# A change to a kernel

A Trainium2 kernel in raw Bass. Each change is traced through the code before it is run; then its result is given, and at the end why.

## The inputs

The reference program's inputs, by name, type and shape:

~~~text
x: float32 [4, 256, 256]
fside_BxSxS_0: float32 [4, 256, 256]
cond_512: float32 [4, 64]
L0_cond_w: float32 [256]
L0_cond_u: float32 [256]
L0_attn_w_qkv: float32 [256, 8192]
L0_attn_w_z: float32 [256, 4096]
L0_attn_w_b: float32 [256, 32]
L0_attn_w_a: float32 [256, 32]
L0_attn_conv_w: float32 [8192, 4]
L0_attn_dt_bias: float32 [32]
L0_attn_a_log: float32 [32]
L0_attn_norm_w: float32 [128]
L0_attn_w_out: float32 [4096, 256]
L0_cond2_w: float32 [256]
L0_cond2_u: float32 [256]
L0_ffn_gate_w: float32 [64, 256]
L0_ffn_gate_bias: float32 [64]
L0_ffn_w1: float32 [64, 64, 256]
L0_ffn_w2: float32 [64, 256, 64]
L0_ffn_shared_up: float32 [256, 256]
L0_ffn_shared_down: float32 [256, 256]
L1_cond_w: float32 [256]
L1_cond_u: float32 [256]
L1_attn_W_in: float32 [1024, 256]
L1_attn_conv_w: float32 [512, 512]
L1_attn_W_x: float32 [160, 512]
L1_attn_W_dt: float32 [512, 128]
L1_attn_b_dt: float32 [512]
L1_attn_D: float32 [512]
L1_attn_W_out: float32 [256, 512]
L1_cond2_w: float32 [256]
L1_cond2_u: float32 [256]
L1_ffn_w_router: float32 [256, 8]
L1_ffn_w_fc: float32 [8, 256, 256]
L1_ffn_w_proj: float32 [8, 256, 256]
~~~

## The kernel

This version passes the check below. Parts that the changes do not touch are left out, as marked.

~~~python
from collections import Counter
from contextlib import ExitStack
from math import log
import concourse.bass as bass
from concourse import mybir
ALU = mybir.AluOpType
ACT = mybir.ActivationFunctionType
F32 = mybir.dt.float32
BF16 = mybir.dt.bfloat16
AX_X = mybir.AxisListType.X
ds = bass.ds
P = 128
B, T, C = 4, 256, 256
CT = C // P
NT = B * T
TT = NT // P
HALF = 512
NH = NT // HALF
NGATES = 4
NKH, NVH, HD = 16, 32, 128
# ... lines 21 to 23 left out
KS = 4
PAIRS = GV * B
SB = 32
CAP = 30.0
# ... lines 28 to 31 left out
class Chain:
    def __init__(self, eng, sem, base=0):
        self.eng, self.sem, self.base, self.n = eng, sem, base, 0
    def __call__(self, ins):
        self.need(self.issue(ins))
    def issue(self, ins):
        self.n += 1
        ins.then_inc(self.sem, 1)
        return self.n
    def need(self, n):
        self.eng.wait_ge(self.sem, self.base + n)
class Uses:
    def __init__(self, base):
        self.base, self.n = base, Counter()
    def take(self, bank):
        n = self.base(bank) + self.n[bank]
        self.n[bank] += 1
        return n
def halves(h):
# ... lines 51 to 60 stand in the diff
    cond = sb("cond", [P, B, 64])
# ... lines 62 to 162 stand in the diff
    mask32 = sb("mask32", [P, P])
    pre, mag, e, l, sp_, g = (sb(n, [P, TT, NVH]) for n in ("pre", "mag", "e", "l", "soft", "g"))
    g3 = sb("g3", [P, TT, 3, NVH])
    grow = sb("grow", [96, NT])
    hi, mid = sb("hi", [96, NT], BF16), sb("mid", [96, NT], BF16)
    decay_in = sem("decay_in")
    ba_full, beta_read, e_ready, l_ready, ga_ready = (
# ... lines 170 to 184 stand in the diff
            for c in range(CT):
                last = pe.matmul(ba[:, tt, :], rT[:, c, tt * P:(tt + 1) * P], wba[:, c, :],
                                 start=(c == 0), stop=(c == CT - 1))
        last.then_inc(ba_full, 1)
        pe.wait_ge(g3_ready, 1)
        for tt in range(TT):
            last = pe.matmul(banks[1][:, tt * NVH:(tt + 1) * NVH], cum[:, tt % 2, :], g[:, tt, :],
                             start=True, stop=True)
        last.then_inc(cols_full, 1)
        for tt in range(TT):
            last = pe.matmul(banks[2 + tt // 4][0:96, tt % 4 * P:(tt % 4 + 1) * P],
# ... lines 196 to 202 stand in the diff
        act.activation(beta[:], ba[:, :, 0:NVH], ACT.Sigmoid).then_inc(beta_read, 1)
        act.activation(ga[:], alog[:], ACT.Exp).then_inc(ga_ready, 1)
        act.wait_ge(mag_ready, 1)
# ... lines 206 to 240 stand in the diff
def bank_plans():
    return dict(
        q_norm=[6, 7] * GK, k_norm=[6, 7], v_turn=[2, 3, 4, 5] * (GV * NH // 4),
        gram=[2, 3, 0, 1] * (GK * B // 2), decay=[4, 5] * (PAIRS // 2),
        project=[0, 1, 6, 7] * (HF // 4) + [0, 1] * ((NF * NH - HF) // 2), gate=[0, 1, 6, 7] * (GV * NH // 4),
        merge=[2, 3, 4, 5] * 2, solve=[2, 3, 4, 5] * 7,
# ... lines 247 to 253 left out
def delta_phase(nc, ctx, a, env, keep):
    sem, banks, xT, rT, ones, cols = (env[k] for k in ("sem", "banks", "xT", "rT", "ones", "cols"))
    EPS, LNHD = cols[:, 0:1], cols[:, 1:2]
    diag_dram, inv_dram = env["diag_dram"], env["inv_dram"]
    beta, neg_g, rows, eye3, mask, identb = (
        keep[k] for k in ("beta", "neg_g", "rows", "eye3", "mask", "identb"))
    ident = env["ident"]
    def sb(name, shape, dt=F32):
        return ctx.enter_context(nc.sbuf_tensor(name, shape, dt))
# ... lines 263 to 274 left out
    dec = sb("dec", [P, 2, 3 * P])
# ... lines 276 to 284 left out
    bank_full = [sem(f"bank_full{b}") for b in range(8)]
    bank_free = [sem(f"bank_free{b}") for b in range(8)]
    wf_in, wz_in, wo_in, small_in, diag_out, diag_in, inv_out, inv_in = (
        sem(n) for n in ("wf_in", "wz_in", "wo_in", "small_in", "diag_out", "diag_in", "inv_out", "inv_in"))
    conv0_ready, conv_ready, feat_ready, sq_ready, rs_ready, u_ready, dec_ready, act_step = (
        sem(n) for n in ("conv0_ready", "conv_ready", "feat_ready", "sq_ready", "rs_ready", "u_ready",
                         "dec_ready", "gdn_act_step"))
    taps_ready, q_ready, sel_ready, m_ready, inv_ready, og_ready, dve_step = (
        sem(n) for n in ("taps_ready", "q_ready", "sel_ready", "m_ready", "inv_ready",
                         "og_ready", "gdn_dve_step"))
    p64_ready, gated, t64_zero = (sem(n) for n in ("p64_ready", "gated", "t64_zero"))
    pe_passed = sem("pe_passed")
# ... lines 297 to 303 left out
    def sync(sp):
        def load_features(g):
            sp.dma_start(wf[:], a["wf"][ds(g, 1), :, :, :, :].rearrange("o p c f n -> (o p) c f n")).then_inc(wf_in, 16)
# ... lines 307 to 309 left out
        def group(g, first, last):
            sp.wait_ge(sel_ready, g + 1)
            sp.dma_start(wz[:], a["wz"][ds(g, 1), :, :, :, :].rearrange("o p c f n -> (o p) c f n")).then_inc(wz_in, 16)
# ... lines 313 to 330 left out
            sp.dma_start(wo[:], a["wo"][ds(g, 1), :, :, :].rearrange("o p v n -> (o p) v n")).then_inc(wo_in, 16)
        groups(sp, group)
    def tensor(pe):
# ... lines 334 to 345 left out
        def mean(uses, plan, n, slot, squares):
            b = bank(uses, plan, n)
            pe.wait_ge(sq_ready, squares)
            pe.matmul(banks[b][:], ones[:], sq[:, slot, :], start=True, stop=True).then_inc(bank_full[b], 1)
# ... lines 350 to 366 left out
        def group(g, first, last_group):
# ... lines 368 to 412 left out
            for v in range(GV):
                b = bank(uses, "merge", v)
                pe.sem_inc(pe_passed, 1)
# ... lines 416 to 424 left out
            for v in range(GV):
                b = bank(uses, "merge", GV + v)
                pe.sem_inc(pe_passed, 1)
# ... lines 428 to 434 left out
            lo, hi = slice(0, 64), slice(64, 128)
            squares = g * 16 + 8
            for step, (t, part) in enumerate(SOLVE):
                m = (m0, m1)[t]
                for v in range(GV):
                    b = bank(uses, "solve", step * GV + v)
                    pe.sem_inc(pe_passed, 1)
# ... lines 442 to 478 left out
        pe.wait_ge(env["consts_in"], 16)
        pe.wait_ge(env["consts_set"], 3)
        for b in range(8):
            pe.sem_inc(bank_free[b], 1)
# ... lines 483 to 490 left out
    def scalar(act):
        ACT_STEPS = GK * NH + NU
        def own_tap(g, n, uses, first=False):
# ... lines 494 to 499 left out
            act.activation(conv[:, n % 8, :], banks[b][:], ACT.Copy,
                           scale=taps[:, n // NH, KS - 1:KS]).then_inc(conv0_ready, 1)
# ... lines 502 to 513 left out
        def root(uses, plan, n, step):
            b = PLANS[plan][n]
            act.wait_ge(bank_full[b], uses.take(b) + 1)
            scale, bias = (1.0 / HD, 0.0) if plan == "rms" else (1.0, LNHD)
            act.activation(rs[:, n % 3, :], banks[b][:], ACT.Ln, scale=scale, bias=EPS).then_inc(act_step, 1)
            act.wait_ge(act_step, step + n + 1)
            act.sem_inc(bank_free[b], 1)
            act.activation(rs[:, n % 3, :], rs[:, n % 3, :], ACT.Exp, scale=-0.5, bias=bias).then_inc(rs_ready, 1)
# ... lines 522 to 530 left out
        def root_k(uses, kh):
# ... lines 532 to 536 left out
            act.activation(iu[:, kh, :], lk[:, kh, :], ACT.Exp, scale=0.5).then_inc(u_ready, 1)
        def group(g, first, last_group):
# ... lines 539 to 543 left out
            def free_gram(n):
                if n % 2:
                    for b in PLANS["gram"][n - 1:n + 1]:
                        act.sem_inc(bank_free[b], 1)
# ... lines 548 to 636 left out
    def vector(dve):
        def take_taps(g, step):
            step(dve.tensor_copy(taps[:], taps_all[:, ds(g, 1), :, :].rearrange("p o f k -> p (o f) k")))
            dve.sem_inc(taps_ready, 1)
        def tap(g, uses, step, n, k):
# ... lines 642 to 651 left out
            else:
                ins.then_inc(conv_ready, 1)
                dve.wait_ge(conv_ready, g * NF * NH + n + 1)
                dve.sem_inc(bank_free[b], 1)
                uses.take(b)
        def add_output(n, uses):
# ... lines 658 to 660 left out
            dve.tensor_tensor(xT[:, c, halves(h)], xT[:, c, halves(h)], banks[b][:],
                              ALU.add).then_inc(bank_free[b], 1)
        def scale_q(g, n, uses):
# ... lines 664 to 666 left out
            dve.tensor_tensor(q, q, rs[:, n % 3, :], ALU.mult).then_inc(q_ready, 1)
        def group(g, first, last_group):
# ... lines 669 to 678 left out
            dve.sem_inc(sel_ready, 1)
# ... lines 680 to 683 left out
            for n in range(GK * B):
                kh, s = n // B, n % B
                b0, b1 = full("gram", 2 * n), full("gram", 2 * n + 1)
                for r in range(2):
                    uses.take(PLANS["decay"][2 * n + r])
                    dve.wait_ge(dec_ready, g * PAIRS + 2 * n + r + 1)
                    dve.sem_inc(bank_free[PLANS["decay"][2 * n + r]], 1)
# ... lines 691 to 731 left out
            dve.sem_inc(inv_ready, 1)
# ... lines 733 to 735 left out
            for n in range(NU):
                v, h = n // NH, n % NH
                b = full("v_turn", n)
                dve.tensor_tensor(z[:, v, 4 * h:4 * h + 4, :], banks[b][:].rearrange("p (t d) -> p t d", t=4),
                                  iu[:, v // 2, 4 * h:4 * h + 4].unsqueeze(2).to_broadcast([P, 4, HD]),
                                  ALU.mult).then_inc(bank_free[b], 1)
# ... lines 742 to 745 left out
            for k, (t, part) in enumerate(SOLVE):
# ... lines 747 to 749 left out
                for v in range(GV):
                    if part in ("low", "high"):
                        uses.take(PLANS["solve"][k * GV + v])
                    else:
                        b = full("solve", k * GV + v)
                        r = slice(0, 128) if part == "cross" else slice(64, 128)
                        dve.tensor_tensor(z[r, v, t::2, :], z[r, v, t::2, :],
                                          banks[b][r, :].rearrange("p (s d) -> p s d", s=B),
                                          ALU.subtract).then_inc(bank_free[b], 1)
# ... lines 759 to 779 left out
        step = Chain(dve, dve_step)
# ... lines 781 to 792 left out
    def gpsimd(pool):
        pool.memset(t64[:], 0.0).then_inc(t64_zero, 1)
        def group(g):
            for n in range(GV * NH):
                out = zs[:, n // NH, halves(n % NH)]
                pool.wait_ge(og_ready, g * GV * NH + n + 1)
                pool.sem_inc(bank_free[PLANS["mix"][n]], 1)
                pool.tensor_tensor(out, out, rs[:, n % 3, :], ALU.mult).then_inc(gated, 1)
# ... lines 801 to 806 stand in the diff
    E, TOP = ((64, 6), (8, 2))[which]
# ... lines 808 to 820 stand in the diff
    rw = sb("rw", [P, CT, E])
    bias = sb("bias", [P, E])
    sc, sb_ = sb("scores", [P, TT, E]), sb("biased", [P, TT, E])
    pad = 8 - TOP
    masked, marked = sb("masked", [P, TT, E + pad]), sb("marked", [P, TT, E + pad])
    top = sb("top", [P, TT, 8])
    w, total = sb("weights", [P, TT, E]), sb("total", [P, TT])
    wT = sb("weights_t", [E, NT])
    row1 = sb("row1", [1, HALF])
    if which == 0:
# ... lines 831 to 834 left out
    hr, h2, hw = (sb(n, [P, 4, HALF]) for n in ("relu", "relu2", "weighted"))
    gate_in, small_in, chunk_done = (named(n) for n in ("gate_in", "small_in", "chunk_done"))
    chunk_in = [named(f"chunk_in{slot}") for slot in range(2)]
    sig_ready, r_ready, logits_full, scores_ready, sub_ready, exp_ready = (
        named(n) for n in ("sig_ready", "r_ready", "logits_full", "scores_ready", "sub_ready", "exp_ready"))
    w_ready, wT_full, wT_ready, dve_step, row_ready = (
# ... lines 841 to 848 stand in the diff
        def load(c, slot):
            sp.dma_start(chunk[:, slot, :, :],
                         a[pre + "chunks"][ds(c, 1), :, :, :].rearrange("o p k n -> (o p) k n")).then_inc(chunk_in[slot], 16)
            sp.dma_start(spread[:, slot, :],
# ... lines 853 to 858 stand in the diff
                load(k * 2 + slot, slot)
        if NC % 2:
            sp.wait_ge(chunk_done, NC - 2)
            load(NC - 1, 0)
    def gpsimd(pool):
        pool.memset(row1[:], 1.0).then_inc(row_ready, 1)
        def unit(n, slot):
            pool.wait_ge(relu_done, n + 1)
            pool.tensor_tensor(h2[:, slot, :], hr[:, slot, :], hr[:, slot, :], ALU.mult).then_inc(square_done, 1)
        with pool.Fori(0, NC) as k:
            for u in range(4):
                unit(k * 4 + u, u)
    def scalar(act):
        act.activation(sig[:], xT[:], ACT.Sigmoid).then_inc(sig_ready, 1)
        act.wait_ge(logits_full, 1)
        src = banks[0][:, 0:TT * E].rearrange("p (t e) -> p t e", t=TT)
        if which == 0:
            act.activation(sc[:], src, ACT.Sigmoid).then_inc(scores_ready, 1)
        else:
            act.wait_ge(sub_ready, 1)
            act.activation(sc[:], sb_[:], ACT.Exp).then_inc(exp_ready, 1)
# ... lines 880 to 893 stand in the diff
            step(dve.tensor_tensor(sb_[:], sc[:], bias[:].unsqueeze(1).to_broadcast([P, TT, E]), ALU.add))
            for tt in range(TT):
                for g in range(EG):
                    last = dve.max(best2[:, tt, g, :], sb_[:, tt, g * 8:g * 8 + 8])
            step(last)
            dve.memset(gs[:, :, EG:], SENTINEL)
            step(dve.tensor_tensor(gs[:, :, 0:EG], best2[:, :, :, 0], best2[:, :, :, 1], ALU.add))
# ... lines 901 to 937 left out
        if which == 0:
            step(dve.tensor_scalar(total[:], total[:], 1e-20, None, ALU.add))
        step(dve.reciprocal(total[:], total[:]))
        if which == 0:
            step(dve.tensor_scalar(total[:], total[:], RSF, None, ALU.mult))
        dve.tensor_tensor(w[:], w[:], total[:].unsqueeze(2).to_broadcast([P, TT, E]), ALU.mult).then_inc(w_ready, 1)
        dve.wait_ge(wT_full, 1)
        dve.tensor_copy(wT[:, 0:HALF], banks[2][0:E, :])
        dve.tensor_copy(wT[:, HALF:], banks[3][0:E, :]).then_inc(wT_ready, 1)
        def unit(n, slot):
            dve.wait_ge(spread_full, n + 1)
# ... lines 949 to 957 stand in the diff
                dve.tensor_tensor(xT[:, c, halves(h)], xT[:, c, halves(h)], banks[4 + 2 * c + h][:], ALU.add)
    def tensor(pe):
        pe.wait_ge(r_ready, 1)
        pe.wait_ge(small_in, 16 * (2 - which))
        for tt in range(TT):
            for c in range(CT):
                last = pe.matmul(banks[0][:, tt * E:(tt + 1) * E], rT[:, c, tt * P:(tt + 1) * P], rw[:, c, :],
# ... lines 965 to 1001 left out
        with pe.Fori(1, NC // 2) as k:
            turn(k * 2, 0, k)
            turn(k * 2 + 1, 1, k)
        if NC % 2:
            turn(NC - 1, 0, NC // 2, shared=which == 0)
        for u in (2, 3):
            second(NC * 4 - 4 + u, u, (NC - 1) % 2, stop=True)
    return dict(sync=sync, tensor=tensor, scalar=scalar, vector=vector, gpsimd=gpsimd)
def mixer_phase(nc, ctx, a, env):
    sem, banks, xT, rT = (env[k] for k in ("sem", "banks", "xT", "rT"))
# ... lines 1012 to 1027 stand in the diff
        sp.dma_start(D[:], a["mixer_d"]).then_inc(wout_in, 16)
    def tensor(pe):
        def unit(n, w, x, kt, m):
            h = n % NH
            for c in range(kt):
                last = pe.matmul(banks[n % 8][:], w[:, c, m * P:(m + 1) * P], x[:, c, halves(h)],
                                 start=(c == 0), stop=(c == kt - 1))
            last.then_inc(unit_full, 1)
        pe.wait_ge(win_in, 16)
        pe.wait_ge(r_ready, 1)
        for n in range(NU):
            unit(n, win, rT, CT, n // NH)
        for n in range(NU, 2 * NU):
            pe.wait_ge(dve_done, n - 7)
            unit(n, win, rT, CT, n // NH)
        pe.wait_ge(wconv_in, 16)
        for n in range(2 * NU, 3 * NU):
            pe.wait_ge(silu_done, n - 15)
            unit(n, wconv, xs, NI, (n - 2 * NU) // NH)
        pe.wait_ge(wout_in, 32)
        pe.wait_ge(dve_done, 2 * NU)
        for n in range(3 * NU, 3 * NU + CT * NH):
            unit(n, wout, y, NI, (n - 3 * NU) // NH)
    def scalar(act):
        act.activation(sig[:], xT[:], ACT.Sigmoid).then_inc(sig_ready, 1)
        for n in range(NU):
# ... lines 1054 to 1062 stand in the diff
        dve.wait_ge(wout_in, 32)
        dve.wait_ge(silu_done, NU)
        for n in range(NU):
            dve.wait_ge(unit_full, 2 * NU + n + 1)
            m = n // NH
            dve.scalar_tensor_tensor(y[:, m, halves(n % NH)], banks[n % 8][:], D[:, m:m + 1],
                                     zs[:, m, halves(n % NH)], ALU.mult, ALU.mult).then_inc(dve_done, 1)
        for n in range(CT * NH):
            dve.wait_ge(unit_full, 3 * NU + n + 1)
            out = xT[:, n // NH, halves(n % NH)]
            dve.tensor_tensor(out, out, banks[n % 8][:], ALU.add)
    def gpsimd(pool):
        pass
    return dict(sync=sync, tensor=tensor, scalar=scalar, vector=vector, gpsimd=gpsimd)
def layers_kernel(nc, a, out):
    with ExitStack() as ctx:
        def sem(name):
            return ctx.enter_context(nc.semaphore(name))
        def sb(name, shape, dt=F32):
            return ctx.enter_context(nc.sbuf_tensor(name, shape, dt))
        env = dict(sem=sem)
# ... lines 1084 to 1105 stand in the diff
            parts.append(mixer_phase(nc, mem, a, env))
        with ExitStack() as mem:
            parts.append(moe_phase(nc, mem, a, env, 1))
        def run(eng, name):
            for n, part in enumerate(parts):
                part[name](eng)
                eng.drain().then_inc(phase_end, 1)
                eng.wait_ge(phase_end, 5 * (n + 1))
        block = ctx.enter_context(nc.Block())
        @block.sync
        def _(sp):
            run(sp, "sync")
            sp.dma_start(out.rearrange("(c p) n -> p c n", p=P), env["xT"][:]).then_inc(out_done, 16)
# ... lines 1119 to 1131 left out
def laid_out(inputs):
# ... lines 1133 to 1151 left out
    d = {
# ... lines 1153 to 1173 left out
        "ident": np.eye(P, dtype=f4), "eye3": np.tile(np.eye(NVH, dtype=f4), (3, 1)),
# ... lines 1175 to 1192 left out
~~~

## The check

Each version is built for the chip and then run in the instruction-level simulator with its race detector on. The run must end, and the outputs must be finite and agree with the reference within bounds. A version can fail by a data race, a semaphore race, a deadlock, NaN or inf, wrong values, a read of memory that it has not written, or a refusal by the build. The simulator fills memory that was never written with NaN and refuses most reads of bytes that still belong to an earlier tile.

## Change 1, to the kernel above

~~~diff
--- before.py
+++ after.py
@@ -51,10 +51,12 @@
     return slice(h * HALF, (h + 1) * HALF)
 def by_seq(ap, nb=B):
     return ap.rearrange("p (b t) -> p b t", b=nb)
-def gates_phase(nc, ctx, a, env):
+def front_phase(nc, ctx, a, env, keep):
     xT, rT, ident, ones, cols = env["xT"], env["rT"], env["ident"], env["ones"], env["cols"]
     gate_dram, sem = env["gate_dram"], env["sem"]
     consts_in, consts_set = env["consts_in"], env["consts_set"]
+    NG0 = 2
+    NK = NG0 * CT
     def sb(name, shape, dt=F32):
         return ctx.enter_context(nc.sbuf_tensor(name, shape, dt))
     f = sb("side", [P, CT, NT])
@@ -62,101 +64,16 @@
     wu = sb("wu", [P, 2 * NGATES, CT])
     tsum, tf = sb("tsum", [P, B]), sb("tf", [P, B])
     thalf, tout = sb("thalf", [P, B]), sb("tout", [P, B])
-    ew, dw = sb("ew", [P, NGATES, CT]), sb("dw", [P, NGATES, CT])
-    decay = sb("decay", [P, NGATES, CT, B])
+    ew, dw = sb("ew", [P, NG0, CT]), sb("dw", [P, NG0, CT])
+    decay = sb("decay", [P, NG0, CT, B])
     ek, ekv, fm = sb("ek", [P, CT, NT]), sb("ekv", [P, CT, NT]), sb("fm", [P, CT, NT])
     nf, df, nb, db = (sb(n, [P, NT]) for n in ("fwd_num", "fwd_den", "bwd_num", "bwd_den"))
-    uk, euk = sb("uk", [P, 2, NT]), sb("euk", [P, 2, NT])
-    gate = sb("gate", [P, 2, CT, NT])
+    euk, eukv = sb("euk", [P, NK, NT]), sb("eukv", [P, 2, NT])
+    gate = sb("gate", [P, NG0, CT, NT])
     sig = sb("sig", [P, CT, NT])
-    side_in, gate_out = sem("side_in"), [sem(f"gate_out{i}") for i in range(NGATES)]
-    tsum_ready, fm_ready, uk_ready, gate_ready = (
-        sem(n) for n in ("tsum_ready", "fm_ready", "uk_ready", "gate_ready"))
-    tf_ready, ew_ready, dw_ready, ek_ready, euk_ready = (
-        sem(n) for n in ("tf_ready", "ew_ready", "dw_ready", "ek_ready", "euk_ready"))
-    dve_step = sem("gates_dve_step")
-    def sync(sp):
-        sp.dma_start(f[:], a["fT"].rearrange("(c p) n -> p c n", p=P)).then_inc(side_in, 16)
-        sp.dma_start(cond[:], a["cond"].partition_broadcast(P)).then_inc(side_in, 16)
-        sp.dma_start(wu[:], a["wu"]).then_inc(side_in, 16)
-        sp.dma_start(xT[:], a["xT"].rearrange("(c p) n -> p c n", p=P)).then_inc(side_in, 16)
-        sp.dma_start(ident[:], a["ident"]).then_inc(consts_in, 16)
-        for i in range(1, NGATES):
-            sp.wait_ge(gate_ready, i + 1)
-            sp.dma_start(gate_dram[i], gate[:, i % 2, :, :]).then_inc(gate_out[i], 16)
-        for i in range(1, NGATES):
-            sp.wait_ge(gate_out[i], 16)
-    def gpsimd(pool):
-        pool.memset(ones[:], 1.0).then_inc(consts_set, 1)
-        pool.memset(cols[:, 0:1], 1e-6).then_inc(consts_set, 1)
-        pool.memset(cols[:, 1:2], -0.5 * log(HD)).then_inc(consts_set, 1)
-    def scalar(act):
-        act.wait_ge(side_in, 64)
-        act.wait_ge(tsum_ready, 1)
-        act.activation(tf[:], tsum[:], ACT.Sigmoid).then_inc(tf_ready, 1)
-        act.activation(sig[:], xT[:], ACT.Sigmoid)
-        act.activation(ew[:], wu[:, 0:NGATES, :], ACT.Exp).then_inc(ew_ready, 1)
-        act.wait_ge(ew_ready, 1)
-        act.activation(dw[:], ew[:], ACT.Exp, scale=-1.0).then_inc(dw_ready, 1)
-        act.wait_ge(fm_ready, 1)
-        act.activation(ek[:], fm[:], ACT.Exp).then_inc(ek_ready, 1)
-        for k in range(NGATES * CT):
-            act.wait_ge(uk_ready, k + 1)
-            act.activation(euk[:, k % 2, :], uk[:, k % 2, :], ACT.Exp).then_inc(euk_ready, 1)
-    def vector(dve):
-        step = Chain(dve, dve_step)
-        dve.wait_ge(side_in, 64)
-        dve.reduce_sum(tsum[:], cond[:], AX_X).then_inc(tsum_ready, 1)
-        dve.tensor_scalar(fm[:], f[:], CAP, None, ALU.min).then_inc(fm_ready, 1)
-        dve.wait_ge(tf_ready, 1)
-        step(dve.tensor_scalar(tout[:], tf[:], 0.2, 0.8, ALU.mult, ALU.add))
-        step(dve.tensor_scalar(thalf[:], tf[:], 0.5, 0.5, ALU.mult, ALU.add))
-        dve.wait_ge(dw_ready, 1)
-        for i in range(NGATES):
-            for c in range(CT):
-                step(dve.tensor_scalar(decay[:, i, c, :], thalf[:], dw[:, i, c:c + 1], None, ALU.mult))
-        dve.wait_ge(ek_ready, 1)
-        step(dve.tensor_tensor(ekv[:], ek[:], f[:], ALU.mult))
-        for i in range(NGATES):
-            for c in range(CT):
-                k = i * CT + c
-                dve.tensor_scalar(uk[:, k % 2, :], f[:, c, :], wu[:, NGATES + i, c:c + 1], CAP,
-                                  ALU.add, ALU.min).then_inc(uk_ready, 1)
-                for b in range(B):
-                    s = slice(b * T, (b + 1) * T)
-                    dec = decay[:, i, c, b:b + 1].to_broadcast([P, T])
-                    for to, of, way in ((nf, ekv, 1), (df, ek, 1), (nb, ekv, -1), (db, ek, -1)):
-                        last = dve.tensor_tensor_scan(to[:, s][:, ::way], dec, of[:, c, s][:, ::way],
-                                                      0.0, ALU.mult, ALU.add)
-                step(last)
-                step(dve.tensor_tensor(nf[:], nf[:], nb[:], ALU.add))
-                step(dve.tensor_tensor(df[:], df[:], db[:], ALU.add))
-                step(dve.tensor_tensor(nf[:], nf[:], ekv[:, c, :], ALU.subtract))
-                step(dve.tensor_tensor(df[:], df[:], ek[:, c, :], ALU.subtract))
-                dve.wait_ge(euk_ready, k + 1)
-                step(dve.tensor_tensor(nb[:], euk[:, k % 2, :], f[:, c, :], ALU.mult))
-                step(dve.tensor_tensor(df[:], df[:], euk[:, k % 2, :], ALU.add))
-                step(dve.tensor_tensor(nf[:], nf[:], nb[:], ALU.add))
-                step(dve.tensor_scalar(df[:], df[:], 1e-8, None, ALU.max))
-                step(dve.reciprocal(df[:], df[:]))
-                step(dve.tensor_tensor(nf[:], nf[:], df[:], ALU.mult))
-                if i == 3 and c == 0:
-                    dve.wait_ge(gate_out[1], 16)
-                step(dve.tensor_tensor(by_seq(gate[:, i % 2, c, :]), by_seq(nf[:]),
-                                       tout[:].unsqueeze(2).to_broadcast([P, B, T]), ALU.mult))
-            dve.sem_inc(gate_ready, 1)
-            if i == 0:
-                dve.wait_ge(euk_ready, 1)
-                step(dve.tensor_tensor(rT[:], sig[:], gate[:, 0, :, :], ALU.mult))
-    def tensor(pe):
-        pe.wait_ge(consts_in, 16)
-    return dict(sync=sync, tensor=tensor, scalar=scalar, vector=vector, gpsimd=gpsimd)
-def decay_phase(nc, ctx, a, env, keep):
-    sem, banks, rT = env["sem"], env["banks"], env["rT"]
     beta, neg_g, rows, eye3, mask, identb = (
         keep[k] for k in ("beta", "neg_g", "rows", "eye3", "mask", "identb"))
-    def sb(name, shape, dt=F32):
-        return ctx.enter_context(nc.sbuf_tensor(name, shape, dt))
+    banks = env["banks"]
     wba = sb("wba", [P, CT, 2 * NVH])
     dtb, alog, ga = sb("dtb", [P, NVH]), sb("alog", [P, NVH]), sb("ga", [P, NVH])
     cum = sb("cum", [P, 2, P])
@@ -170,15 +87,14 @@
         sem(n) for n in ("ba_full", "beta_read", "e_ready", "l_ready", "ga_ready"))
     mag_ready, g3_ready, cols_full, rows_full = (
         sem(n) for n in ("mag_ready", "g3_ready", "cols_full", "rows_full"))
-    dve_step = sem("decay_dve_step")
-    def sync(sp):
+    def load_decay(sp):
         sp.dma_start(wba[:], a["wba"].rearrange("(c p) n -> p c n", p=P)).then_inc(decay_in, 16)
         sp.dma_start(dtb[:], a["dt_bias"].partition_broadcast(P)).then_inc(decay_in, 16)
         sp.dma_start(alog[:], a["a_log"].partition_broadcast(P)).then_inc(decay_in, 16)
         sp.dma_start(cum[:], a["cum"]).then_inc(decay_in, 16)
         sp.dma_start(mask32[:], a["mask"]).then_inc(decay_in, 16)
         sp.dma_start(eye3[:], a["eye3"]).then_inc(decay_in, 16)
-    def tensor(pe):
+    def decay_tensor(pe):
         pe.wait_ge(decay_in, 96)
         ba = banks[0][:].rearrange("p (t n) -> p t n", t=TT)
         for tt in range(TT):
@@ -196,7 +112,7 @@
                              g3[:, tt, :, :].rearrange("p a h -> p (a h)"), cum[:, tt % 2, :],
                              start=True, stop=True)
         last.then_inc(rows_full, 1)
-    def scalar(act):
+    def decay_scalar(act):
         act.wait_ge(decay_in, 96)
         act.wait_ge(ba_full, 1)
         ba = banks[0][:].rearrange("p (t n) -> p t n", t=TT)
@@ -206,35 +122,139 @@
         act.activation(e[:], mag[:], ACT.Exp, scale=-1.0).then_inc(e_ready, 1)
         act.wait_ge(e_ready, 1)
         act.activation(l[:], e[:], ACT.Ln, bias=1.0).then_inc(l_ready, 1)
+    def decay_vector(dve, step):
+        def early():
+            dve.wait_ge(decay_in, 96)
+            dve.tensor_copy(mask[:], mask32[:])
+            dve.tensor_copy(identb[:], env["ident"][:])
+            dve.wait_ge(beta_read, 1)
+            ba = banks[0][:].rearrange("p (t n) -> p t n", t=TT)
+            step(dve.tensor_tensor(pre[:], ba[:, :, NVH:], dtb[:].unsqueeze(1).to_broadcast([P, TT, NVH]), ALU.add))
+            dve.scalar_tensor_tensor(mag[:], pre[:], -1.0, pre[:], ALU.mult, ALU.max).then_inc(mag_ready, 1)
+        def middle():
+            dve.wait_ge(l_ready, 1)
+            step(dve.scalar_tensor_tensor(sp_[:], pre[:], 0.0, l[:], ALU.max, ALU.add))
+            dve.wait_ge(ga_ready, 1)
+            step(dve.scalar_tensor_tensor(g[:], sp_[:], -1.0, ga[:].unsqueeze(1).to_broadcast([P, TT, NVH]),
+                                          ALU.mult, ALU.mult))
+            dve.tensor_copy(g3[:], g[:].unsqueeze(2).to_broadcast([P, TT, 3, NVH])).then_inc(g3_ready, 1)
+        def late():
+            dve.wait_ge(cols_full, 1)
+            dve.tensor_scalar(neg_g[:], banks[1][:, 0:TT * NVH].rearrange("p (t n) -> p t n", t=TT), -1.0, None, ALU.mult)
+            dve.wait_ge(rows_full, 1)
+            dve.tensor_copy(grow[:, 0:HALF], banks[2][0:96, :])
+            step(dve.tensor_copy(grow[:, HALF:], banks[3][0:96, :]))
+            step(dve.tensor_copy(hi[:], grow[:]))
+            step(dve.tensor_tensor(grow[:], grow[:], hi[:], ALU.subtract))
+            step(dve.tensor_copy(mid[:], grow[:]))
+            step(dve.tensor_tensor(grow[:], grow[:], mid[:], ALU.subtract))
+            dve.tensor_copy(rows[0:32, :], hi[0:32, :])
+            dve.tensor_copy(rows[32:64, :], mid[32:64, :])
+            step(dve.tensor_copy(rows[64:96, :], grow[64:96, :]))
+        return early, middle, late
+    side_in, gate_out, gate_ready = (sem(n) for n in ("side_in", "gate_out", "gate_ready"))
+    tsum_ready, fm_ready, uk_ready, own_ready, own_used = (
+        sem(n) for n in ("tsum_ready", "fm_ready", "uk_ready", "own_ready", "own_used"))
+    tf_ready, dw_ready, ew_ready, ek_ready, euk_ready, r_ready = (
+        sem(n) for n in ("tf_ready", "dw_ready", "ew_ready", "ek_ready", "euk_ready", "r_ready"))
+    dve_step, pool_step = sem("front_dve_step"), sem("front_pool_step")
+    def sync(sp):
+        sp.dma_start(f[:], a["fT"].rearrange("(c p) n -> p c n", p=P)).then_inc(side_in, 16)
+        sp.dma_start(cond[:], a["cond"].partition_broadcast(P)).then_inc(side_in, 16)
+        sp.dma_start(wu[:], a["wu"]).then_inc(side_in, 16)
+        sp.dma_start(xT[:], a["xT"].rearrange("(c p) n -> p c n", p=P)).then_inc(side_in, 16)
+        sp.dma_start(ident[:], a["ident"]).then_inc(consts_in, 16)
+        load_decay(sp)
+        sp.wait_ge(gate_ready, 1)
+        sp.dma_start(gate_dram[:, :, :], gate[:, 1, :, :]).then_inc(gate_out, 16)
+        sp.wait_ge(gate_out, 16)
+    def gpsimd(pool):
+        pool.memset(ones[:], 1.0).then_inc(consts_set, 1)
+        pool.memset(cols[:, 0:1], 1e-6).then_inc(consts_set, 1)
+        pool.memset(cols[:, 1:2], -0.5 * log(HD)).then_inc(consts_set, 1)
+        pool.wait_ge(side_in, 80)
+        for k in range(NK):
+            i, c = k // CT, k % CT
+            pool.tensor_scalar(euk[:, k, :], f[:, c, :], wu[:, NGATES + i, c:c + 1], CAP,
+                               ALU.add, ALU.min).then_inc(uk_ready, 1)
+        pool.wait_ge(ek_ready, 1)
+        for k in range(NK):
+            own = euk[:, k, :]
+            pool.wait_ge(euk_ready, k + 1)
+            pool.tensor_tensor(own, own, ek[:, k % CT, :], ALU.subtract).then_inc(pool_step, 1)
+            pool.wait_ge(pool_step, k + 1)
+            if k >= 2:
+                pool.wait_ge(own_used, k - 1)
+            pool.tensor_tensor(eukv[:, k % 2, :], own, f[:, k % CT, :], ALU.mult).then_inc(own_ready, 1)
+    def scalar(act):
+        act.wait_ge(side_in, 80)
+        act.wait_ge(fm_ready, 1)
+        act.activation(ek[:], fm[:], ACT.Exp).then_inc(ek_ready, 1)
+        act.activation(ew[:], wu[:, 0:NG0, :], ACT.Exp).then_inc(ew_ready, 1)
+        act.wait_ge(ew_ready, 1)
+        act.activation(dw[:], ew[:], ACT.Exp, scale=-1.0).then_inc(dw_ready, 1)
+        for k in range(NK):
+            act.wait_ge(uk_ready, k + 1)
+            act.activation(euk[:, k, :], euk[:, k, :], ACT.Exp).then_inc(euk_ready, 1)
+            if k == 0:
+                act.wait_ge(tsum_ready, 1)
+                act.activation(tf[:], tsum[:], ACT.Sigmoid)
+                act.activation(sig[:], xT[:], ACT.Sigmoid).then_inc(tf_ready, 1)
+        decay_scalar(act)
     def vector(dve):
         step = Chain(dve, dve_step)
-        dve.wait_ge(decay_in, 96)
-        dve.tensor_copy(mask[:], mask32[:])
-        dve.tensor_copy(identb[:], env["ident"][:])
-        dve.wait_ge(beta_read, 1)
-        ba = banks[0][:].rearrange("p (t n) -> p t n", t=TT)
-        step(dve.tensor_tensor(pre[:], ba[:, :, NVH:], dtb[:].unsqueeze(1).to_broadcast([P, TT, NVH]), ALU.add))
-        dve.scalar_tensor_tensor(mag[:], pre[:], -1.0, pre[:], ALU.mult, ALU.max).then_inc(mag_ready, 1)
-        dve.wait_ge(l_ready, 1)
-        step(dve.scalar_tensor_tensor(sp_[:], pre[:], 0.0, l[:], ALU.max, ALU.add))
-        dve.wait_ge(ga_ready, 1)
-        step(dve.scalar_tensor_tensor(g[:], sp_[:], -1.0, ga[:].unsqueeze(1).to_broadcast([P, TT, NVH]),
-                                      ALU.mult, ALU.mult))
-        dve.tensor_copy(g3[:], g[:].unsqueeze(2).to_broadcast([P, TT, 3, NVH])).then_inc(g3_ready, 1)
-        dve.wait_ge(cols_full, 1)
-        dve.tensor_scalar(neg_g[:], banks[1][:, 0:TT * NVH].rearrange("p (t n) -> p t n", t=TT), -1.0, None, ALU.mult)
-        dve.wait_ge(rows_full, 1)
-        dve.tensor_copy(grow[:, 0:HALF], banks[2][0:96, :])
-        step(dve.tensor_copy(grow[:, HALF:], banks[3][0:96, :]))
-        step(dve.tensor_copy(hi[:], grow[:]))
-        step(dve.tensor_tensor(grow[:], grow[:], hi[:], ALU.subtract))
-        step(dve.tensor_copy(mid[:], grow[:]))
-        step(dve.tensor_tensor(grow[:], grow[:], mid[:], ALU.subtract))
-        dve.tensor_copy(rows[0:32, :], hi[0:32, :])
-        dve.tensor_copy(rows[32:64, :], mid[32:64, :])
-        step(dve.tensor_copy(rows[64:96, :], grow[64:96, :]))
-    def gpsimd(pool):
-        pass
+        dve.wait_ge(side_in, 80)
+        dve.tensor_scalar(fm[:], f[:], CAP, None, ALU.min).then_inc(fm_ready, 1)
+        dve.reduce_sum(tsum[:], cond[:], AX_X).then_inc(tsum_ready, 1)
+        dve.wait_ge(ek_ready, 1)
+        step(dve.tensor_tensor(ekv[:], ek[:], f[:], ALU.mult))
+        dve.wait_ge(dw_ready, 1)
+        dve.wait_ge(tf_ready, 1)
+        step(dve.tensor_scalar(tout[:], tf[:], 0.2, 0.8, ALU.mult, ALU.add))
+        step(dve.tensor_scalar(thalf[:], tf[:], 0.5, 0.5, ALU.mult, ALU.add))
+        for i in range(NG0):
+            for c in range(CT):
+                step(dve.tensor_scalar(decay[:, i, c, :], thalf[:], dw[:, i, c:c + 1], None, ALU.mult))
+        def scans(k):
+            i, c = k // CT, k % CT
+            for b in range(B):
+                s = slice(b * T, (b + 1) * T)
+                dec = decay[:, i, c, b:b + 1].to_broadcast([P, T])
+                for to, of, way in ((nf, ekv, 1), (df, ek, 1), (nb, ekv, -1), (db, ek, -1)):
+                    last = dve.tensor_tensor_scan(to[:, s][:, ::way], dec, of[:, c, s][:, ::way],
+                                                  0.0, ALU.mult, ALU.add)
+            step(last)
+        def combine(k):
+            i, c = k // CT, k % CT
+            dve.tensor_tensor(nf[:], nf[:], nb[:], ALU.add)
+            step(dve.tensor_tensor(df[:], df[:], db[:], ALU.add))
+            dve.wait_ge(own_ready, k + 1)
+            step(dve.tensor_tensor(df[:], df[:], euk[:, k, :], ALU.add))
+            step(dve.tensor_scalar(df[:], df[:], 1e-8, None, ALU.max))
+            dve.tensor_tensor(nf[:], nf[:], eukv[:, k % 2, :], ALU.add).then_inc(own_used, 1)
+            step(dve.reciprocal(df[:], df[:]))
+            for b in range(B):
+                s = slice(b * T, (b + 1) * T)
+                last = dve.scalar_tensor_tensor(gate[:, i, c, s], nf[:, s], tout[:, b:b + 1], df[:, s],
+                                                ALU.mult, ALU.mult)
+            step(last)
+        for k in range(CT):
+            scans(k)
+            combine(k)
+        dve.tensor_tensor(rT[:], sig[:], gate[:, 0, :, :], ALU.mult).then_inc(r_ready, 1)
+        early, middle, late = decay_vector(dve, step)
+        scans(2)
+        early()
+        combine(2)
+        middle()
+        scans(3)
+        combine(3)
+        dve.sem_inc(gate_ready, 1)
+        late()
+    def tensor(pe):
+        pe.wait_ge(consts_in, 16)
+        pe.wait_ge(r_ready, 1)
+        decay_tensor(pe)
     return dict(sync=sync, tensor=tensor, scalar=scalar, vector=vector, gpsimd=gpsimd)
 HF = 2 * GK * NH
 NU = GV * NH
@@ -801,6 +821,90 @@
         with pool.Fori(0, NG) as g:
             group(g)
     return dict(sync=sync, tensor=tensor, scalar=scalar, vector=vector, gpsimd=gpsimd)
+def late_gates(nc, ctx, a, env, named):
+    def sb(n, shape, dt=F32):
+        return ctx.enter_context(nc.sbuf_tensor("late_" + n, shape, dt))
+    G = 2
+    gates = env["gates"][:].rearrange("p g c (b t) -> p g (c b) t", b=B)
+    side = sb("side", [P, CT, NT])
+    slices = side[:].rearrange("p c (b t) -> p (c b) t", b=B)
+    wu, cond = sb("wu", [P, 2 * NGATES, CT]), sb("cond", [P, B, 64])
+    tsum, tf, tout, thalf = (sb(n, [P, B]) for n in ("tsum", "tf", "tout", "thalf"))
+    ew, dw = sb("ew", [P, G, CT]), sb("dw", [P, G, CT])
+    factors, now = sb("factors", [P, CT, B, 2 * G + 1]), sb("now", [P, 2 * G + 1])
+    f = sb("slice", [P, T])
+    ex = sb("exps", [P, 1 + G, T])
+    ekv, own, ownv = sb("ekv", [P, T]), sb("own", [P, G, T]), sb("ownv", [P, G, T])
+    nf, df, nb, db = (sb(n, [P, G, T]) for n in ("fwd_num", "fwd_den", "bwd_num", "bwd_den"))
+    side_in, tsum_ready, tf_ready, ew_ready, dw_ready, ex_ready, exp_done, step_done = (
+        named("late_" + n) for n in ("side_in", "tsum_ready", "tf_ready", "ew_ready", "dw_ready", "ex_ready",
+                                     "exp_done", "dve_step"))
+    BEFORE_SLICES, SLICE_STEPS = 1, 13
+    def sync(sp):
+        sp.dma_start(side[:], a["fT"].rearrange("(c p) n -> p c n", p=P)).then_inc(side_in, 16)
+        sp.dma_start(cond[:], a["cond"].partition_broadcast(P)).then_inc(side_in, 16)
+        sp.dma_start(wu[:], a["wu"]).then_inc(side_in, 16)
+    def scalar(act):
+        act.wait_ge(side_in, 48)
+        act.wait_ge(tsum_ready, 1)
+        act.activation(tf[:], tsum[:], ACT.Sigmoid).then_inc(tf_ready, 1)
+        act.activation(ew[:], wu[:, G:2 * G, :], ACT.Exp).then_inc(ew_ready, 1)
+        act.wait_ge(ew_ready, 1)
+        act.activation(dw[:], ew[:], ACT.Exp, scale=-1.0).then_inc(dw_ready, 1)
+    def exp(act, k):
+        act.wait_ge(ex_ready, k + 1)
+        act.activation(ex[:], ex[:], ACT.Exp).then_inc(exp_done, 1)
+    def total(dve):
+        dve.wait_ge(side_in, 48)
+        dve.reduce_sum(tsum[:], cond[:], AX_X).then_inc(tsum_ready, 1)
+    def vector(dve):
+        step = Chain(dve, step_done)
+        dve.wait_ge(tf_ready, 1)
+        dve.wait_ge(dw_ready, 1)
+        dve.tensor_scalar(tout[:], tf[:], 0.2, 0.8, ALU.mult, ALU.add)
+        step(dve.tensor_scalar(thalf[:], tf[:], 0.5, 0.5, ALU.mult, ALU.add))
+        assert step.n == BEFORE_SLICES
+        for c in range(CT):
+            for g in range(G):
+                dve.tensor_scalar(factors[:, c, :, g], thalf[:], dw[:, g, c:c + 1], None, ALU.mult)
+                dve.tensor_copy(factors[:, c, :, G + g], wu[:, NGATES + G + g, c:c + 1].to_broadcast([P, B]))
+            dve.tensor_copy(factors[:, c, :, 2 * G], tout[:])
+    def part(dve, k, u):
+        step = Chain(dve, step_done, BEFORE_SLICES + k * SLICE_STEPS)
+        step.n = (0, 2, 2, 4, 5, 6, 10, 11)[u]
+        if u == 0:
+            dve.tensor_copy(now[:], factors[:].rearrange("p c b n -> p (c b) n")[:, ds(k, 1), :]
+                            .rearrange("p o n -> p (o n)"))
+            step(dve.tensor_copy(f[:], slices[:, ds(k, 1), :].rearrange("p o t -> p (o t)")))
+            for g in range(G):
+                dve.tensor_scalar(ex[:, 1 + g, :], f[:], now[:, G + g:G + g + 1], CAP, ALU.add, ALU.min)
+            step(dve.tensor_scalar(ex[:, 0, :], f[:], CAP, None, ALU.min))
+            dve.sem_inc(ex_ready, 1)
+        elif u == 2:
+            dve.wait_ge(exp_done, k + 1)
+            step(dve.tensor_tensor(ekv[:], ex[:, 0, :], f[:], ALU.mult))
+            step(dve.tensor_tensor(own[:], ex[:, 1:, :], ex[:, 0:1, :].to_broadcast([P, G, T]), ALU.subtract))
+        elif u in (3, 4):
+            to_num, to_den, way = ((nf, df, 1), (nb, db, -1))[u - 3]
+            for g in range(G):
+                dec = now[:, g:g + 1].to_broadcast([P, T])
+                for to, of in ((to_num, ekv[:]), (to_den, ex[:, 0, :])):
+                    last = dve.tensor_tensor_scan(to[:, g, ::way], dec, of[:, ::way], 0.0, ALU.mult, ALU.add)
+            step(last)
+        elif u == 5:
+            dve.tensor_tensor(ownv[:], own[:], f[:].unsqueeze(1).to_broadcast([P, G, T]), ALU.mult)
+            dve.tensor_tensor(nf[:], nf[:], nb[:], ALU.add)
+            step(dve.tensor_tensor(df[:], df[:], db[:], ALU.add))
+            step(dve.tensor_tensor(df[:], df[:], own[:], ALU.add))
+            step(dve.tensor_scalar(df[:], df[:], 1e-8, None, ALU.max))
+            step(dve.tensor_tensor(nf[:], nf[:], ownv[:], ALU.add))
+        elif u == 6:
+            step(dve.reciprocal(df[:], df[:]))
+        elif u == 7:
+            step(dve.scalar_tensor_tensor(nf[:], nf[:], now[:, 2 * G:2 * G + 1], df[:], ALU.mult, ALU.mult))
+            step(dve.tensor_copy(gates[:, :, ds(k, 1), :].rearrange("p g o t -> p g (o t)"), nf[:]))
+            assert step.n == SLICE_STEPS
+    return dict(sync=sync, scalar=scalar, exp=exp, total=total, vector=vector, part=part)
 def moe_phase(nc, ctx, a, env, which):
     sem, banks, xT, rT, ones, ident = (env[k] for k in ("sem", "banks", "xT", "rT", "ones", "ident"))
     name = f"ffn{which}_"
@@ -808,13 +912,13 @@
     NM = 32 if which == 0 else 16
     NS = 2 if which == 0 else 0
     EG, TOPG = 8, 4
-    gate_no = 1 if which == 0 else 3
     pre = f"L{which}_"
     def sb(n, shape, dt=F32):
         return ctx.enter_context(nc.sbuf_tensor(name + n, shape, dt))
     def named(n):
         return sem(name + n)
-    gate, sig = sb("gate", [P, CT, NT]), sb("sig", [P, CT, NT])
+    gate = sb("gate", [P, CT, NT])[:] if which == 0 else env["gates"][:, 1, :, :]
+    sig = sb("sig", [P, CT, NT])
     NC = (NM + NS) // 2
     chunk = sb("chunk", [P, 2, 4, 2 * P])
     spread = sb("spread", [E, 2, 2 * P])
@@ -841,8 +945,10 @@
         named(n) for n in ("w_ready", "wT_full", "wT_ready", "dve_step", "row_ready"))
     hidden_full, relu_done, square_done, spread_full, hidden_done, acc_full = (
         named(n) for n in ("hidden_full", "relu_done", "square_done", "spread_full", "hidden_done", "acc_full"))
+    late = late_gates(nc, ctx, a, env, named) if which == 0 else None
     def sync(sp):
-        sp.dma_start(gate[:], env["gate_dram"][gate_no]).then_inc(gate_in, 16)
+        if which == 0:
+            sp.dma_start(gate, env["gate_dram"]).then_inc(gate_in, 16)
         sp.dma_start(rw[:], a[pre + "router"].rearrange("(c p) e -> p c e", p=P)).then_inc(small_in, 16)
         if which == 0:
             sp.dma_start(bias[:], a["gate_bias"].partition_broadcast(P)).then_inc(small_in, 16)
@@ -853,6 +959,8 @@
                          a[pre + "spread"][ds(c, 1), :, :].rearrange("o e n -> (o e) n")).then_inc(chunk_in[slot], 16)
         load(0, 0)
         load(1, 1)
+        if late:
+            late["sync"](sp)
         with sp.Fori(1, NC // 2) as k:
             for slot in range(2):
                 sp.wait_ge(chunk_done, k * 2 + slot - 1)
@@ -880,14 +988,23 @@
         def unit(n, slot):
             act.wait_ge(hidden_full, n + 1)
             act.activation(hr[:, slot, :], banks[slot % 2][:], ACT.Relu).then_inc(relu_done, 1)
-        with act.Fori(0, NC) as k:
-            for u in range(4):
-                unit(k * 4 + u, u)
+        if late:
+            late["scalar"](act)
+        with act.Fori(0, NC // 2) as k:
+            for u in range(8):
+                unit(k * 8 + u, u % 4)
+                if late and u == 1:
+                    late["exp"](act, k)
+        for u in range(NC % 2 * 4):
+            unit(NC // 2 * 8 + u, u)
     def vector(dve):
         step = Chain(dve, dve_step)
-        dve.wait_ge(gate_in, 16)
+        if which == 0:
+            dve.wait_ge(gate_in, 16)
         dve.wait_ge(sig_ready, 1)
-        dve.tensor_tensor(rT[:], sig[:], gate[:], ALU.mult).then_inc(r_ready, 1)
+        dve.tensor_tensor(rT[:], sig[:], gate, ALU.mult).then_inc(r_ready, 1)
+        if late:
+            late["total"](dve)
         dve.wait_ge(small_in, 16 * (2 - which))
         if which == 0:
             dve.wait_ge(scores_ready, 1)
@@ -949,9 +1066,15 @@
             dve.wait_ge(square_done, n + 1)
             dve.tensor_tensor(hw[:, slot, :], h2[:, slot, :], banks[2 + slot % 2][:], ALU.mult)\
                .then_inc(hidden_done, 1)
-        with dve.Fori(0, NC) as k:
-            for u in range(4):
-                unit(k * 4 + u, u)
+        if late:
+            late["vector"](dve)
+        with dve.Fori(0, NC // 2) as k:
+            for u in range(8):
+                unit(k * 8 + u, u % 4)
+                if late:
+                    late["part"](dve, k, u)
+        for u in range(NC % 2 * 4):
+            unit(NC // 2 * 8 + u, u)
         dve.wait_ge(acc_full, 1)
         for c in range(CT):
             for h in range(NH):
@@ -1012,16 +1135,15 @@
     NI = 4
     def sb(n, shape, dt=F32):
         return ctx.enter_context(nc.sbuf_tensor("mixer_" + n, shape, dt))
-    gate, sig = sb("gate", [P, CT, NT]), sb("sig", [P, CT, NT])
+    gate, sig = env["gates"][:, 0, :, :], sb("sig", [P, CT, NT])
     win, wconv, wout = sb("win", [P, CT, 2 * NI * P]), sb("wconv", [P, NI, NI * P]), sb("wout", [P, NI, C])
     D = sb("d", [P, NI])
     xs, zs, y = (sb(n, [P, NI, NT]) for n in ("x", "z", "y"))
-    gate_in, win_in, wconv_in, wout_in, sig_ready, r_ready = (
-        sem("mixer_" + n) for n in ("gate_in", "win_in", "wconv_in", "wout_in", "sig_ready", "r_ready"))
+    win_in, wconv_in, wout_in, sig_ready, r_ready = (
+        sem("mixer_" + n) for n in ("win_in", "wconv_in", "wout_in", "sig_ready", "r_ready"))
     unit_full, silu_done, dve_done = (sem("mixer_" + n) for n in ("unit_full", "silu_done", "dve_done"))
     NU = NI * NH
     def sync(sp):
-        sp.dma_start(gate[:], env["gate_dram"][2]).then_inc(gate_in, 16)
         sp.dma_start(win[:], a["mixer_in"].rearrange("(c p) e -> p c e", p=P)).then_inc(win_in, 16)
         sp.dma_start(wconv[:], a["mixer_conv"].rearrange("(c p) e -> p c e", p=P)).then_inc(wconv_in, 16)
         sp.dma_start(wout[:], a["mixer_out"].rearrange("(c p) e -> p c e", p=P)).then_inc(wout_in, 16)
@@ -1054,9 +1176,8 @@
             act.wait_ge(unit_full, NU + n + 1)
             act.activation(zs[:, n // NH, halves(n % NH)], banks[n % 8][:], ACT.Silu).then_inc(silu_done, 1)
     def vector(dve):
-        dve.wait_ge(gate_in, 16)
         dve.wait_ge(sig_ready, 1)
-        dve.tensor_tensor(rT[:], sig[:], gate[:], ALU.mult).then_inc(r_ready, 1)
+        dve.tensor_tensor(rT[:], sig[:], gate, ALU.mult).then_inc(r_ready, 1)
         for n in range(NU):
             dve.wait_ge(unit_full, n + 1)
             dve.tensor_copy(xs[:, n // NH, halves(n % NH)], banks[n % 8][:]).then_inc(dve_done, 1)
@@ -1084,22 +1205,21 @@
         env["banks"] = [ctx.enter_context(nc.psum_tensor(f"bank{i}", [P, 512], F32)) for i in range(8)]
         env["xT"], env["rT"] = sb("xT", [P, CT, NT]), sb("rT", [P, CT, NT])
         env["ident"], env["ones"], env["cols"] = sb("ident", [P, P]), sb("ones", [P, P]), sb("cols", [P, 2])
-        env["gate_dram"] = nc.dram_tensor("gate_dram", (NGATES, P, CT, NT), F32).ap()
+        env["gate_dram"] = nc.dram_tensor("gate_dram", (P, CT, NT), F32).ap()
         env["diag_dram"] = nc.dram_tensor("diag_dram", (4, PAIRS, 2, SB, SB), F32).ap()
         env["inv_dram"] = nc.dram_tensor("inv_dram", (4, PAIRS, 2, SB, SB), F32).ap()
         env["consts_in"], env["consts_set"] = sem("consts_in"), sem("consts_set")
         phase_end, out_done = sem("phase_end"), sem("out_done")
         parts = []
-        with ExitStack() as mem:
-            parts.append(gates_phase(nc, mem, a, env))
         with ExitStack() as kept:
             keep = {n: kept.enter_context(nc.sbuf_tensor(n, shape, dt)) for n, shape, dt in (
                 ("beta", [P, TT, NVH], F32), ("neg_g", [P, TT, NVH], F32), ("rows", [96, NT], BF16),
                 ("eye3", [96, NVH], F32), ("mask", [P, P], BF16), ("identb", [P, P], BF16))}
             with ExitStack() as mem:
-                parts.append(decay_phase(nc, mem, a, env, keep))
+                parts.append(front_phase(nc, mem, a, env, keep))
             with ExitStack() as mem:
                 parts.append(delta_phase(nc, mem, a, env, keep))
+        env["gates"] = sb("gates", [P, 2, CT, NT])
         with ExitStack() as mem:
             parts.append(moe_phase(nc, mem, a, env, 0))
         with ExitStack() as mem:
~~~

### Trace

1. The hunks in order.
 - Gates and decay merge into `front_phase`. `NG0 = 2`, `NK = 4`; `ew`, `dw`, `decay` and `euk` are resized, `eukv` is new and `uk` goes.
 - Its `sync` issues four DMAs on `side_in`, one on `consts_in` and the six of `load_decay` on `decay_in`. It then waits `gate_ready` and stores one gate to `gate_dram`.
 - Its `gpsimd` now makes `euk` and `eukv`. Its `scalar` and `vector` are rewritten with waits of `side_in` at 80. Its `tensor` waits `consts_in` and `r_ready`, then runs the decay matmuls.
 - `late_gates` is new: 13 chained steps per slice, over 8 slices, written to `gates`.
 - `moe_phase` changes `gate`, hooks `late` into its loops, and runs act and dve with `Fori(0, NC // 2)` and a tail.
 - `mixer_phase` reads `gates[:, 0]` and drops `gate_in`.
 - `layers_kernel` allocates `gates` after the delta phase, has a smaller `gate_dram`, and has one phase fewer.

2. `side_in`, who increments it. The new `sync` has `f[:]`, `cond[:]`, `wu[:]` and `xT[:]`, each ending `.then_inc(side_in, 16)`. The next line is `sp.dma_start(ident[:], a["ident"]).then_inc(consts_in, 16)`, which goes elsewhere. The total is 4 * 16 = 64.

3. `side_in`, who waits. There are three waits: `pool.wait_ge(side_in, 80)`, `act.wait_ge(side_in, 80)` and `dve.wait_ge(side_in, 80)`. The removed code waited `wait_ge(side_in, 64)` with the same four DMAs. Is there a fifth increment somewhere?
 - `load_decay` has six DMAs, all on `decay_in` (96, matching `wait_ge(decay_in, 96)`).
 - `gate_out` and `consts_set` are other names.
 - `late_gates` creates its own `side_in` through `named("late_" + n)`, a different semaphore in a later phase, local to that function.
 - The front phase is printed whole, apart from a few decay lines: the matmul operands and the `beta` activation. Those sit behind the waits on tensor and scalar, and no line there is a natural place for a load.
 A DMA raises its semaphore to its full increment and no further; the Trainium skill's DMA page says the 16 engines or the sequencer supply exactly that count. So `side_in` stops at 64.

4. What each engine does then.
 - Pool runs its three memsets and stops at 80.
 - Act stops at its first instruction, and so does Vector.
 - Tensor passes `consts_in` at 16 and stops at `r_ready`, which only Vector increments.
 - Sync issues 11 loads and stops at `gate_ready`, again Vector's to increment.
 `phase_end` therefore never reaches 5. Every schedule ends here, in the first phase.

5. Could the build refuse earlier, for space? Front phase bytes per partition:
 - env: 8192 + 8192 + 512 + 512 + 8 = 17416.
 - `keep`: 1024 + 1024 + 2048 + 128 + 256 + 256 = 4736.
 - Own tiles: `f` 8192, `ek`/`ekv`/`fm` 24576, four scan rows 16384, `euk` 16384, `eukv` 8192, `gate` 16384, `sig` 8192, small ones about 1.3 KB. That is about 99.6 KB.
 - Decay tiles: about 20 KB.
 The sum is near 142 KB against roughly 208 KiB.
 In ffn0 the growth is `gates` 16384 plus about 27 KB for `late_*`. The visible tiles there total about 70 KB, so there is ample room. Delta is not charged with `gates`, because `env["gates"]` is allocated after its block.

6. New operands. Pool's `tensor_scalar` and `tensor_tensor` use only SBUF tiles (`euk`, `eukv`, `f`, `wu`, `ek`), so its lack of PSUM access does not matter. The new Vector ops take at most one PSUM input. Names: `late_side`, `late_cond` and the rest differ from `side` and `cond`. `gate` as an AP serves `sp.dma_start(gate, env["gate_dram"])` with shape [128, 2, 1024] on both sides. Nothing here points to a refusal.

7. Asserts in the builder code. `step.n == BEFORE_SLICES`: there is one chained step, `thalf`, so 1 = 1. Slice steps by `u`: u=0 goes 0→2, u=2 goes 2→4, u=3 →5, u=4 →6, u=5 has four steps →10, u=6 →11, u=7 →13 = `SLICE_STEPS`. The starts tuple `(0, 2, 2, 4, 5, 6, 10, 11)` matches, and the assert holds.

8. Late loops. `NC = (32 + 2) // 2 = 17`, so `Fori(0, 8)` covers units 0 to 63 and the tail covers 64 to 67. There are 8 slices, CT * B. Trip 0: Vector does unit 0, then `ex_ready` becomes 1. Act does units 0 and 1, then waits `ex_ready` at 1. Vector's `u == 2` waits `exp_done` at 1. Middle trip k=4 waits 5 and 5; the last, k=7, waits 8 and 8. These counts agree. ffn1 has NC = 8, four trips of eight units and no tail.

9. Pool's front chain, if it were reached. For k=0, `pool_step` reaches 1. For k=2, `own_used` must be 1, incremented by `combine(0)` after its read of `eukv[:, 0]`; for k=3 it must be 2. `combine(k)` waits `own_ready` at k + 1. The order holds with no cycle, so step 4's stop is the only one found in this phase.

10. Could a race be reported before the stall? Before it, only DMAs into distinct tiles and three memsets into `ones` and two columns of `cols` run. `mask32`, `eye3`, `ident` and `xT` are each written once. Pool writes no byte that a DMA writes, and nothing reads yet. No pair conflicts.

11. Weighing. The stall is certain on every schedule and comes at the first compute instructions: three engines wait for 80 on a semaphore whose four loads give 64. Build refusal looks unlikely from the sums and asserts, and nothing earlier can race. The expected outcome is a hang, whether the build or the simulator reports it. The one reservation is an unseen increment, which the printed `sync` leaves no place for.

Verdict before the run: it deadlocks (chance of passing: 2 in 100).

### Result

The version deadlocked.

~~~text
DeadlockException: Deadlock detected!
simulate(): machine quiescent with 12 timeline(s) still parked — deadlock:
  The program has branches, so an instruction said to be still to come may never run.
  Core 0: ACT is stuck at I-3021 (EventSemaphore, just before kernel.py:192): side_in (Sem114) is 64 and must be >= 80. Everything found on this core that adds to it has run; SP I-55 (DMACopy, kernel.py:165) is the last in program order.
  Core 0: DVE is stuck at I-4397 (TensorScalarPtr, kernel.py:207): side_in (Sem114) is 64 and must be >= 80. Everything found on this core that adds to it has run; SP I-55 (DMACopy, kernel.py:165) is the last in program order.
  Core 0: PL is stuck at I-6718 (TensorScalarPtr, kernel.py:178): side_in (Sem114) is 64 and must be >= 80. Everything found on this core that adds to it has run; SP I-55 (DMACopy, kernel.py:165) is the last in program order.
  Core 
~~~

## Trying a fix

Steps 2 and 3 found this. Four loads give side_in 4 * 16 = 64, exactly where the cut message parks ACT, DVE and PL against 80; its last adder, SP I-55, is a DMACopy. The repair must wait for 64. The ident load counts on consts_in, so early() needs that wait before copying identb.

~~~diff
--- before.py
+++ after.py
@@ -127,4 +127,5 @@
             dve.wait_ge(decay_in, 96)
             dve.tensor_copy(mask[:], mask32[:])
+            dve.wait_ge(consts_in, 16)
             dve.tensor_copy(identb[:], env["ident"][:])
             dve.wait_ge(beta_read, 1)
@@ -173,5 +174,5 @@
         pool.memset(cols[:, 0:1], 1e-6).then_inc(consts_set, 1)
         pool.memset(cols[:, 1:2], -0.5 * log(HD)).then_inc(consts_set, 1)
-        pool.wait_ge(side_in, 80)
+        pool.wait_ge(side_in, 64)
         for k in range(NK):
             i, c = k // CT, k % CT
@@ -188,5 +189,5 @@
             pool.tensor_tensor(eukv[:, k % 2, :], own, f[:, k % CT, :], ALU.mult).then_inc(own_ready, 1)
     def scalar(act):
-        act.wait_ge(side_in, 80)
+        act.wait_ge(side_in, 64)
         act.wait_ge(fm_ready, 1)
         act.activation(ek[:], fm[:], ACT.Exp).then_inc(ek_ready, 1)
@@ -204,5 +205,5 @@
     def vector(dve):
         step = Chain(dve, dve_step)
-        dve.wait_ge(side_in, 80)
+        dve.wait_ge(side_in, 64)
         dve.tensor_scalar(fm[:], f[:], CAP, None, ALU.min).then_inc(fm_ready, 1)
         dve.reduce_sum(tsum[:], cond[:], AX_X).then_inc(tsum_ready, 1)
~~~

Each of the three waits is now met exactly when all four loads have landed. The ident load brings consts_in to 16 without waiting on any compute engine, so the added wait cannot stall, and it orders the copy to identb after the load. No count or space total moves. The remaining risk is a fault that the stall hid, most likely in late_gates, where factors is written without a chained step and read in the first slice. Chance of passing: 77 in 100.

The patched version failed with a data race.

~~~text
RaceCondition: Single-core race (core 0)
READ(late_factors) without proper synchronization with prior op WRITE(late_factors) which is DVE instruction #1745, but this READ is only synchronized with DVE instructions through #1744.
Prior Instruction I-6409 : DVE TensorScalarPtr wait:S[ffn0_late_dve_step]>=1 out=[dt.float32@late_factors_set:[[40, 128], [5, 4]]] in=[dt.float32@late_thalf_set:[[4, 128], [1, 4]], dt.float32@late_dw_set:[[4, 128], [1, 1]]] op0=AluOpType.mult reverse0=False op1=AluOpType.bypass reverse1=False apply_transpose=False is_tensor_scalar_addr=False is_scalar_tensor_tensor=False is_tensor_tensor_scan=False negate_second_output=False 
Current Instruction I-6431 : DVE TensorCopy out=[dt.float32@late_now_set:[[5, 128], [1, 5]]] in=[dt.float32@late_factors_set:R[DVE_tmp_6436][[40, 128], [1, 5]]] 
~~~

### A second try, on top of the first

The first fault is gone: the run got past the front phase, and a race that the stall hid now shows. In late_gates, vector fills factors after the chained step of thalf, but none of those writes passes through step. Then part at u == 0 copies factors into now on the same engine. Nothing waited for the writes: the message's WRITE(late_factors) is DVE instruction #1745, while the READ is synchronized only through #1744. The change added both lines. A repair can chain the last write to factors and wait for it before slice 0. That is one more increment of step_done, so BEFORE_SLICES, the base of every slice's counts, becomes 2, and its assert must stand after the new step. One step after the loop covers all writes, since the engine finishes them in order.

~~~diff
--- before.py
+++ after.py
@@ -841,5 +841,5 @@
         named("late_" + n) for n in ("side_in", "tsum_ready", "tf_ready", "ew_ready", "dw_ready", "ex_ready",
                                      "exp_done", "dve_step"))
-    BEFORE_SLICES, SLICE_STEPS = 1, 13
+    BEFORE_SLICES, SLICE_STEPS = 2, 13
     def sync(sp):
         sp.dma_start(side[:], a["fT"].rearrange("(c p) n -> p c n", p=P)).then_inc(side_in, 16)
@@ -865,10 +865,11 @@
         dve.tensor_scalar(tout[:], tf[:], 0.2, 0.8, ALU.mult, ALU.add)
         step(dve.tensor_scalar(thalf[:], tf[:], 0.5, 0.5, ALU.mult, ALU.add))
-        assert step.n == BEFORE_SLICES
         for c in range(CT):
             for g in range(G):
                 dve.tensor_scalar(factors[:, c, :, g], thalf[:], dw[:, g, c:c + 1], None, ALU.mult)
                 dve.tensor_copy(factors[:, c, :, G + g], wu[:, NGATES + G + g, c:c + 1].to_broadcast([P, B]))
-            dve.tensor_copy(factors[:, c, :, 2 * G], tout[:])
+            last = dve.tensor_copy(factors[:, c, :, 2 * G], tout[:])
+        step(last)
+        assert step.n == BEFORE_SLICES
     def part(dve, k, u):
         step = Chain(dve, step_done, BEFORE_SLICES + k * SLICE_STEPS)
~~~

The wait for step_done at 2 follows every write to factors and precedes the loop, so the copy to now is ordered. Slice k then starts from 2 + 13 * k, and the starts tuple is relative to that base, so later counts still agree and the moved assert holds at 2. Inside a slice each value read on Vector lies behind a chained step, exp_done or the wait for side_in. What remains is a third fault in lines not yet reached. Chance of passing: 88 in 100.

The patched version passed the check.

The passing run confirms waits of 64 and the chained last write to `factors`; the patched version was not run on a chip. The patch cures both faults and gives up nothing of the change. No run shows that, as the first try says, `early()` "needs that wait": the `decay_in` loads come after the `ident` load, and their strongly ordered increments follow each engine's earlier writes. That hunk may be more order than needed.

## Why change 1 failed

The rule is that a wait can be met only if the increments reach its value; before the change the same four loads were met by waits of 64. A chip would be harmed too (not run): the Trainium skill's page on hangs lists unsatisfiable semaphore waits as a cause.

The second fault has its own rule: queue order on Vector does not make a read of what it just wrote safe, as the skill's page on Vector states. Its measurements also show one intervening Vector operation removing the stale read, and `unit(0, 0)` puts one between the writes to `factors` and the copy into `now`. So the race is the check's finding, and harm on a chip is not shown. `late_gates` is new, so no earlier line protected these.

The trace in hindsight. The forecast was right, for the real cause; steps 2 and 3 decided it. One side remark is false. Step 3 calls the phase printed "apart from a few decay lines", naming "the matmul operands and the `beta` activation". Both are printed, for instance `act.activation(beta[:], ba[:, :, 0:NVH], ACT.Sigmoid)`. Step 11's reservation about an unseen increment is therefore settled by the print. The run also shows that the build did not refuse the kernel, the doubt of steps 5 and 6. Steps 7 and 8 count the steps and trips of `late_gates` and do not ask whether the writes to `factors` are waited for. The first run never got there; the patched version needed that wait.

To carry over. When a change merges phases and rewrites their loads and waits, count the increments each semaphore receives, times 16 for these loads, and compare the total with every wait on that name. Where it adds a chain of steps, check also that the last write to each tile read later is covered by a wait, such as the wait of a chained step at or after that write on the same engine.
